# A change to a kernel

A Trainium2 kernel in raw Bass. Each change is traced through the code before it is run; then its result is given, and at the end why.

## The inputs

The reference program's inputs, by name, type and shape:

~~~text
x: float32 [32, 64, 1024]
cond_512: float32 [32, 128]
L0_cond_weights: float32 [4, 64, 64, 3]
L0_cond_biases: float32 [4, 64]
L0_cond_mod_w: float32 [4, 64, 128]
L0_cond_mod_b: float32 [4, 64]
L0_ffn_A: float32 [8, 16, 1024]
L0_ffn_B: float32 [8, 1024, 16]
L0_ffn_Wr: float32 [8, 1024]
L0_ffn_br: float32 [8]
L1_cond_weights: float32 [4, 64, 64, 3]
L1_cond_biases: float32 [4, 64]
L1_cond_mod_w: float32 [4, 64, 128]
L1_cond_mod_b: float32 [4, 64]
L1_ffn_gate: float32 [8, 16]
L1_ffn_kernel: float32 [1024, 1024]
L1_ffn_bias: float32 [1024]
L1_ffn_lora_A: float32 [16, 32, 1024]
L1_ffn_lora_B: float32 [16, 1024, 32]
L1_ffn_lora_A_shared: float32 [32, 1024]
L1_ffn_lora_B_shared: float32 [1024, 32]
L2_cond_weights: float32 [4, 64, 64, 3]
L2_cond_biases: float32 [4, 64]
L2_cond_mod_w: float32 [4, 64, 128]
L2_cond_mod_b: float32 [4, 64]
L2_ffn_base_W: float32 [1024, 1024]
L2_ffn_gate_W: float32 [28, 1024]
L2_ffn_lora_A: float32 [28, 8, 1024]
L2_ffn_lora_B: float32 [28, 1024, 8]
L3_cond_weights: float32 [4, 64, 64, 3]
L3_cond_biases: float32 [4, 64]
L3_cond_mod_w: float32 [4, 64, 128]
L3_cond_mod_b: float32 [4, 64]
L3_ffn_W: float32 [1024, 1024]
L3_ffn_b: float32 [1024]
L3_ffn_A: float32 [1024, 32]
L3_ffn_Bmat: float32 [32, 1024]
L3_ffn_LiMEs: float32 [8, 32]
~~~

## The kernel

This version passes the check below. Parts that the changes do not touch are left out, as marked.

~~~python
from contextlib import ExitStack
import concourse.bass as bass
from concourse import mybir
F32 = mybir.dt.float32
F32R = mybir.dt.float32r
U32 = mybir.dt.uint32
ACT = mybir.ActivationFunctionType
ALU = mybir.AluOpType
AX_X = mybir.AxisListType.X
RMAX = bass.bass_isa.ReduceOp.max
ds = bass.ds
LAYERS = 4
P = 128
B, C, L = 32, 64, 1024
M = L // 2
PAIRS = B // 2
GROUPS = PAIRS // 2
KB = L // P
STYLE = 128
TAPS = 3
CONV_SCALE = 1.0 / float((C * TAPS ** 2) ** 0.5)
DEMOD_EPS = 1e-8
S0, G1, G2, G3, DS, CB, BT1, BT2, BT3, BX = range(10)
NMOD = 10
WIN = 4
EDGE_OPS = 10
EDGE_GROUPS = ((0, 4), (4, 12), (16, 16))
EDGE_SETS = len(EDGE_GROUPS)
EDGE_MOST = 16
EDGE_STEPS = {0: 1, 3: 2}
HELD = 14
PROJ_W = (136, 64, 252, 32)
Z_OPS = (5, 0, 16, 0)
def build(nc, a, out):
    ctx = ExitStack()
    with ctx:
        def sb(name, shape, dt=F32, stack=ctx):
            return stack.enter_context(nc.sbuf_tensor(name, shape, dt))
        def sem(name):
            return ctx.enter_context(nc.semaphore(name))
        def f(t):
            return t.bitcast(F32)
        xs = nc.dram_tensor("x_state", (B, C, 2, M), F32, kind="Internal").ap()
        xs_rows = xs.rearrange("(n s) c h m -> n (s c) (h m)", s=2)
        xs_conv = xs.rearrange("(n s) c h m -> h n c s m", s=2)
        xs_edge = xs.rearrange("b c h m -> h c b m")
        x_rows = a["x"].rearrange("(n s) c l -> n (s c) l", s=2)
        x_conv = a["x"].rearrange("(n s) c l -> n c s l", s=2)
        x_edge = a["x"].rearrange("b c l -> c b l")
        mixed_a_dram = nc.dram_tensor("mixed_a_dram", (GROUPS, P, KB * 32), F32, kind="Internal").ap()
        mixed_b_dram = nc.dram_tensor("mixed_b_dram", (GROUPS, 32, L), F32, kind="Internal").ap()
        out_rows = out.rearrange("(n s) c l -> n (s c) l", s=2)
        kernel_cols = a["L1_ffn_kernel"].rearrange("(b p h) (s n) -> h s p b n", h=2, p=P, s=8)
        with ExitStack() as area:
            nat_0 = sb("nat_0", [P, 8, P], stack=area)
            nat_s = sb("nat_s", [P, 8, P], stack=area)
            mix_in = [sb(f"mix_in_{m}", [P, 4 * L], stack=area) for m in "ab"]
            mixed = [sb(f"mixed_{m}", [P, GROUPS, 256], stack=area) for m in "ab"]
            gate_rep = sb("gate_rep", [P, GROUPS], stack=area)
            gate_own = sb("gate_own", [P, 8], stack=area)
            gate_mat = sb("gate_mat", [P, 8, GROUPS], stack=area)
        with ExitStack() as area:
            x_last = sb("x_last", [P, HELD, L], stack=area)
            zp_st = sb("zp_st", [3 * 32, B * C], F32R, stack=area)
            w_T = sb("w_T", [P, P], stack=area)
            route = sb("route", [P, 9, P], stack=area)
            d_slice = sb("d_slice", [P, PAIRS, 8], stack=area)
            col = sb("col", [P, 4, PAIRS], stack=area)
            maxes = sb("maxes", [P, 8], stack=area)
            limes_of = sb("limes_of", [P, PAIRS, 96], stack=area)
        w_hi = sb("w_hi", [P, KB, L], F32R)
        w_lo = sb("w_lo", [P, KB, L], F32R)
        gu_hi, gu_lo = (sb(f"gu_{r}", [P, 2, TAPS, C], F32R) for r in ("hi", "lo"))
        fb_hi, fb_lo = (sb(f"fb_{r}", [P, 2, WIN, C], F32R) for r in ("hi", "lo"))
        with ExitStack() as area:
            e_all = sb("e_all", [C, 2, EDGE_MOST, 2, 4], stack=area)
            e_x = sb("e_x", [C, EDGE_MOST, 18], stack=area)
            e_h = sb("e_h", [C, EDGE_MOST, 16], stack=area)
            e_z = sb("e_z", [P, EDGE_MOST, 14], stack=area)
            e_z2 = sb("e_z2", [P, EDGE_MOST, 12], stack=area)
        mod_w_nat = sb("mod_w_nat", [C, 4, STYLE])
        wsq_nat = sb("wsq_nat", [C, 4, C])
        wsq_T = sb("wsq_T", [C, 4, 2, C])
        with ExitStack() as area:
            mod_w_T = sb("mod_w_T", [STYLE, 4, 2, C], stack=area)
            var = sb("var", [P, 4, B], stack=area)
            std = sb("std", [P, 4, B], stack=area)
            newton = sb("newton", [P, 4, B], stack=area)
            scaled = sb("scaled", [P, 2, TAPS, C], stack=area)
            down_nat = sb("down_nat", [P, TAPS, 2, C], stack=area)
            first_nat = sb("first_nat", [P, 4, C], stack=area)
        x_hi = sb("x_hi", [P, 2, M + 2], F32R)
        x_lo = sb("x_lo", [P, 2, M + 2], F32R)
        with ExitStack() as area:
            wsq_up = sb("wsq_up", [P, 4, C * TAPS], stack=area)
            wsq_tmp = wsq_up[0:C]
            up_nat = wsq_up[C:P].rearrange("p a b -> p (a b)")[:, 0:8 * C].rearrange("p (j h c) -> p j h c", j=4, h=2)
            pair_sum = sb("pair_sum", [P, 2, 2, C], stack=area)
        x_in = sb("x_in", [P, 2, M])
        y_nat = [sb(f"y_nat{q}", [P, M]) for q in range(2)]
        y_hi = sb("y_hi", [P, KB, P], F32R)
        y_lo = sb("y_lo", [P, KB, P], F32R)
        ident = sb("ident", [P, P])
        w_nat = sb("w_nat", [P, 4, C * TAPS])
        mod_b_col = sb("mod_b_col", [P, 4])
        bias_col = sb("bias_col", [P, 4])
        style_nat = sb("style_nat", [B, STYLE])
        up_st = sb("up_st", [P, TAPS, 2, C])
        mid_nat = sb("mid_nat", [P, TAPS, P])
        first_hi, first_lo = (sb(f"first_{r}", [P, 2, P], F32R) for r in ("hi", "lo"))
        mid_hi, mid_lo = (sb(f"mid_{r}", [P, 2, 2, C], F32R) for r in ("hi", "lo"))
        up_hi, up_lo = (sb(f"up_{r}", [P, 6, C], F32R) for r in ("hi", "lo"))
        down_T = sb("down_T", [P, TAPS, C])
        mid_T = sb("mid_T", [P, TAPS, P])
        first_T = sb("first_T", [C, TAPS, 2, C])
        style_T = sb("style_T", [STYLE, B])
        s_all = sb("s_all", [P, 4, B])
        s_sq = sb("s_sq", [P, 4, B])
        d_all = sb("d_all", [P, 4, B])
        bias_v = sb("bias_v", [P, 2, B])
        mods = sb("mods", [P, NMOD, B])
        up_bias = sb("up_bias", [P, B, 12])
        mods_pair = sb("mods_pair", [P, 2, NMOD, 2])
        xp_hi = sb("xp_hi", [P, 2, M + 4], F32R)
        xp_lo = sb("xp_lo", [P, 2, M + 4], F32R)
        end_f = sb("end_f", [C, EDGE_MOST])
        end_hi, end_lo = (sb(f"end_{r}", [C, B, 2], F32R) for r in ("hi", "lo"))
        filt = [sb(f"filt{q}", [P, WIN, 2, 2, C], F32R) for q in range(2)]
        x_res = sb("x_res", [P, 2, L])
        kernel_in = x_in[:].rearrange("p s n -> p (s n)").rearrange("p (k n) -> p k n", k=KB)
        e_first = sb("e_first", [C, 2, EDGE_GROUPS[0][1], 2, 4])
        e_y = sb("e_y", [P, B, 2, 2])
        def e_in(g):
            return (e_first if g == 0 else e_all)[:, :, 0:EDGE_GROUPS[g][1]]
        def e_in_nat(g):
            n = EDGE_GROUPS[g][1]
            t = (e_first if g == 0 else e_all)[:].rearrange("p a b e m -> p (a b e m)")
            return t[:, 0:16 * n].rearrange("p (b e w) -> p b e w", b=n, e=2)
        with ExitStack() as area:
            proj_0 = sb("proj_0", [P, KB, PROJ_W[0]], stack=area)
            y_f = sb("y_f", [P, KB, P], stack=area)
            with ExitStack() as inner:
                nat_b = sb("nat_b", [P, 8, 224], stack=inner)
            bm_raw = sb("bm_raw", [96, L], stack=area)
            to_anchor = sb("to_anchor", [P, P], stack=area)
            limes_rep = sb("limes_rep", [P, 32], stack=area)
            own = sb("own", [P, PAIRS], stack=area)
            odd = sb("odd", [P, 1], stack=area)
            limes_T = sb("limes_T", [32, 8], stack=area)
        proj_hi = sb("proj_hi", [P, KB, max(PROJ_W)], F32R)
        proj_lo = sb("proj_lo", [P, KB, max(PROJ_W)], F32R)
        tail_hi = sb("tail_hi", [P, 2, L], F32R)
        tail_lo = sb("tail_lo", [P, 2, L], F32R)
        proj_raw = sb("proj_raw", [P, KB, C])
        tail_raw = sb("tail_raw", [C + 1, L])
        z_sb = sb("z_sb", [P, 256])
        z_small = sb("z_small", [P, 160])
        zt_hi = sb("zt_hi", [P, 2, P], F32R)
        zt_lo = sb("zt_lo", [P, 2, P], F32R)
        ones = sb("ones", [P, 28])
        two_ones = sb("two_ones", [C + 2, P], F32R)
        router_b = sb("router_b", [P, 8])
        limes = sb("limes", [8, 32])
        h_slice = sb("h_slice", [P, PAIRS, 8])
        raw = sb("raw", [P, 4, L])
        stage = raw[:, 0:2, :]
        x_nat = raw[:, 0:2, :]
        x_out = raw[:, 2:4, :]
        bm_st = tail_lo[0:96, 1]
        zt_nat = raw[0:96, 2:4, :].rearrange("p a b -> p (a b)")
        ps = ctx.enter_context(nc.psum_tensor("ps", [P, 8, 512], F32))
        names = """first_loaded prep_loaded style_loaded ident_ready conv_forms forms_T forms_out s_pe sq_ready d_pe
            var_ready std_ready bias_in bias_pe mods_ready pads_ready
            small_loaded narrow_pe wide_pe raw_act raw_dve shared_ready bias_row kernel_loaded kernel_act kernel_dve
            gate_loaded gate_ready mix_pe mix_act mix_stored mixed_loaded mixed_act mixed_dve base_act base_dve nat_ready
            cleared sq_forms modw_T modw_out forms_hi
            fin_small fin_limes limes_pe limes_ready bm_act bm_ready fin_pe fin_dve fin_pool fin_act fin_m fin_hi fin_z fin_o fin_x fin_stored
            pe_t pe_y pe_b pe_p pe_k pe_z pe_zt pe_o pe_e
            act_g act_t act_f act_y act_x act_b act_p act_k act_z act_zt
            dve_mp dve_g dve_t dve_y dve_x dve_b dve_l dve_p dve_end dve_k dve_z dve_zt dve_o dve_e
            x_loaded e_loaded chain adapt_loaded adapt_act adapt_dve""".split()
        s = {n: sem(n) for n in names}
        filt_shifted = [sem(f"filt_shifted{q}") for q in range(2)]
        res_loaded = [sem(f"res_loaded{q}") for q in range(2)]
        stored = [sem(f"stored{q}") for q in range(2)]
        raw_loaded = [sem(f"raw_loaded{t}") for t in range(4)]
        mix_loaded = [sem(f"mix_loaded_{m}") for m in "ab"]
        fin_loaded = [sem(f"fin_loaded{n}") for n in range(HELD)]
        block = ctx.enter_context(nc.Block())
        def pid(l, k):
            return PAIRS * l + k
        def smp(l, k, q):
            return 2 * (PAIRS * l + k) + q + 1
        def edge_count(l, g, step):
            return EDGE_OPS * (EDGE_SETS * l + g) + step
        def edge_set(k):
            return sum(2 * k >= first for first, _ in EDGE_GROUPS) - 1
        def edge_stage(l, g, stage_no):
            return 4 * (EDGE_SETS * l + g) + stage_no
        def is_zero(k):
            return isinstance(k, int) and k == 0
        def w(l, name):
            return a[f"L{l}_{name}"]
        def cond_loaded(l):
            return (s["first_loaded"], 7 * 16) if l == 0 else (s["prep_loaded"], 7 * 16 * l)
        def load_cond_weights(eng, l):
            if l > 0:
                eng.wait_ge(s["mods_ready"], l)
            for h in range(2):
                r = slice(C * h, C * h + C)
                eng.dma_start(w_nat[r], w(l, "cond_weights").rearrange("i o c k -> o i (c k)")).then_inc(cond_loaded(l)[0], 16)
                eng.dma_start(mod_b_col[r], w(l, "cond_mod_b").rearrange("i c -> c i"),
                              allow_slow_non_contiguous=True).then_inc(cond_loaded(l)[0], 16)
        def load_cond_rest(eng, l):
            if l > 0:
                eng.wait_ge(s["dve_e"], edge_count(l, 0, 0))
                eng.wait_ge(s["pe_k"], pid(l - 1, PAIRS - 1) + 1)
            for h in range(2):
                eng.dma_start(bias_col[C * h:C * h + C], w(l, "cond_biases").rearrange("i c -> c i"),
                              allow_slow_non_contiguous=True).then_inc(cond_loaded(l)[0], 16)
            eng.dma_start(mod_w_nat[:], w(l, "cond_mod_w").rearrange("i c d -> c i d")).then_inc(cond_loaded(l)[0], 16)
        def sp_load_x(sp, l, k):
            if not (l == 0 and is_zero(k)):
                sp.wait_ge(s["dve_x"], 2 * pid(l, k))
            if l > 0 and is_zero(k):
                sp.wait_ge(s["forms_T"], l + 1)
            for h in range(2):
                r = slice(C * h, C * h + C)
                if l == 0:
                    sp.dma_start(x_nat[r, :, 0:L - h], x_conv[k][:, :, h:L]).then_inc(s["x_loaded"], 16)
                else:
                    sp.dma_start(x_in[r], xs_conv[h, k]).then_inc(s["x_loaded"], 16)
        def pool_load_edge(gp, l, g):
            first, count = EDGE_GROUPS[g]
            if g > 0:
                gp.wait_ge(s["mods_ready"], l + 1)
            if not (l == 0 and g == 0):
                gp.wait_ge(s["dve_e"], edge_count(l, g - 1, 2))
            if l == 0:
                for side in range(2):
                    gp.dma_start(e_in_nat(g)[:, :, side, :],
                                 x_edge[:, first:first + count, side * (L - 8):side * (L - 8) + 8]).then_inc(s["e_loaded"], 16)
                return
            for q in range(2):
                gp.wait_ge(stored[q], 16 * (GROUPS * (l - 1) + (first + count) // 4 + 1))
            for h in range(2):
                for side in range(2):
                    gp.dma_start(e_in(g)[:, h, :, side, :],
                                 xs_edge[h, :, first:first + count, side * (M - 4):side * (M - 4) + 4]).then_inc(s["e_loaded"], 16)
        def edge_loads(l, g):
            return 32 * (g + 1) if l == 0 else 32 * EDGE_SETS + 64 * (EDGE_SETS * (l - 1) + g + 1)
        def sp_shift_filter(sp, l, k):
            for q in range(2):
                sp.wait_ge(s["dve_k"], smp(l, k, q))
                t = f(filt[q][:])
                sp.dma_start(t[0:C, 1:WIN, :, 1, :], t[C:P, 0:WIN - 1, :, 0, :]).then_inc(filt_shifted[q], 16)
                sp.dma_start(t[C:P, :, :, 1, :], t[0:C, :, :, 0, :]).then_inc(filt_shifted[q], 16)
        def load_residual(sp, l, i, j):
            sp.wait_ge(stored[j], 16 * (i + GROUPS * l + 1))
            sp.dma_start(x_res[:, j, :], (x_rows if l == 0 else xs_rows)[2 * i + j]).then_inc(res_loaded[j], 16)
        def store_x(sp, l, i, j):
            sp.wait_ge(s["dve_o"], pid(l, 2 * i + j) + 2)
            sp.dma_start(xs_rows[2 * i + j], (x_out if l == 0 else x_res)[:, j, :]).then_inc(stored[j], 16)
        def sp_step(sp, l, i, j, more, load_next):
            n = 2 * i + j
            load_residual(sp, l, i, j)
            if more and load_next:
                sp_load_x(sp, l, n + 3)
            if l == 0 and load_next and j == 1:
                load_kernel(sp, i + 2)
            if l == 1 and j == 0 and more:
                load_mixed_a(sp, i + 1)
            if more:
                sp_shift_filter(sp, l, n + 2)
            if l == 1 and j == 1 and more:
                load_mixed_b(sp, i + 1)
            if l + 1 == LAYERS and not more:
                return
            store_x(sp, l, i, j)
        def sp_drain(sp, l):
            i = GROUPS - 1
            load_residual(sp, l, i, 0)
            store_x(sp, l, i, 0)
            load_residual(sp, l, i, 1)
            sp_load_x(sp, l + 1, 0)
            sp_load_x(sp, l + 1, 1)
            sp_shift_filter(sp, l + 1, 0)
            store_x(sp, l, i, 1)
            sp_load_x(sp, l + 1, 2)
            sp_shift_filter(sp, l + 1, 1)
        def act_root(act, l):
            act.wait_ge(s["var_ready"], l + 1)
            nc.scalar.activation(std[:], var[:], ACT.Sqrt).then_inc(s["std_ready"], 1)
        def act_filter_in(act, l, k, par):
            act.wait_ge(s["dve_mp"], pid(l, k) + 1)
            if not (l == 0 and is_zero(k)):
                act.wait_ge(s["pe_b"], pid(l, k))
            for q in range(2):
                nc.scalar.activation(gu_hi[:, q], down_T[:], ACT.Copy,
                                     scale=mods_pair[:, par, G3, q:q + 1]).then_inc(s["act_g"], 1)
        def act_halves(act, l, k, par):
            act.wait_ge(s["pe_b"], pid(l, k) + 1)
            for q in range(2):
                nc.scalar.activation(fb_hi[:, q], halves_ps[:, q], ACT.Copy,
                                     scale=mods_pair[:, par, G2, q:q + 1]).then_inc(s["act_b"], 1)
        def act_split_x(act, l, k, par):
            act.wait_ge(s["x_loaded"], 32 * (pid(l, k) + 1))
            if not (l == 0 and is_zero(k)):
                act.wait_ge(s["pe_p"], smp(l, k - 1, 1))
            for q in range(2):
                nc.scalar.activation(x_hi[:, q, 1:M + 1], x_part(l, q), ACT.Copy,
                                     scale=mods_pair[:, par, S0, q:q + 1]).then_inc(s["act_x"], 1)
        def x_part(l, q):
            return x_in[:, q] if l > 0 else x_nat[:, q, 0:L - 1:2]
        def act_first(act, l, k, q, par):
            act.wait_ge(s["pe_p"], smp(l, k, q))
            nc.scalar.activation(xp_hi[:, q, 1:M + 1], ps[:, 3 + 2 * q, :], ACT.Identity,
                                 bias=mods_pair[:, par, BX, q:q + 1]).then_inc(s["act_p"], 1)
        def act_filter(act, l, k, par):
            act.wait_ge(s["pe_k"], pid(l, k) + 1)
            if not (l == 0 and is_zero(k)):
                act.wait_ge(s["pe_y"], smp(l, k - 1, 1))
            for q in range(2):
                nc.scalar.activation(filt[q][:, :, 0, 0, :], filter_ps[:, q], ACT.Copy,
                                     scale=mods_pair[:, par, G1, q:q + 1]).then_inc(s["act_k"], 1)
        def act_y(act, l, k, q, par):
            act.wait_ge(s["pe_y"], smp(l, k, q))
            nc.scalar.activation(y_nat[q][:], ps[:, 6 + q, :], ACT.Identity, bias=mods_pair[:, par, CB, q:q + 1],
                                 scale=mods_pair[:, par, DS, q:q + 1]).then_inc(s["act_y"], 1)
        def act_split_y(act, l, k):
            for q in range(2):
                src = ps[:, 3 + 2 * q, :].rearrange("p (b c) -> p b c", c=C)
                act.wait_ge(s["pe_t"], smp(l, k, q))
                if l > 0:
                    nc.scalar.activation(y_hi[:, :, C * q:C * q + C], src, ACT.Copy).then_inc(s["act_t"], 1)
                if l == 0:
                    nc.scalar.activation(y_f[:, :, C * q:C * q + C], src, ACT.Copy).then_inc(s["act_f"], 1)
        def whole_y(n, q):
            return smp(0, n, q)
# ... lines 340 to 427 left out
        def link(dve, ins):
            links[0] += 1
            ins.then_inc(s["chain"], 1)
            dve.wait_ge(s["chain"], links[0])
        def tap(t, i, k):
            return t[:, i, :].rearrange("p (c k) -> p c k", k=TAPS)[:, :, k]
        def dve_prep_sq(dve, l):
            v = nc.vector
            dve.wait_ge(*cond_loaded(l))
            link(dve, v.tensor_tensor(wsq_tmp, w_nat[0:C], w_nat[0:C], ALU.mult))
            v.tensor_reduce(wsq_nat[:].rearrange("p i c -> p (i c)"),
                            wsq_tmp.rearrange("p i (c k) -> p (i c) k", k=TAPS), AX_X, ALU.add).then_inc(s["sq_forms"], 1)
# ... lines 440 to 480 left out
        def copy_modw(copy, l):
            for h in range(2):
                copy(mod_w_T[:, :, h, :], ps[:, 2, 0:4 * C].rearrange("p (i c) -> p i c", c=C))
                last = copy(wsq_T[:, :, h, :], ps[0:C, 2, 4 * C:8 * C].rearrange("p (i c) -> p i c", c=C))
            if l == 0:
                last = copy(style_T[:], ps[:, 4, 4 * C:4 * C + B])
            return last
# ... lines 488 to 496 left out
        def act_copy(dst, src):
            return nc.scalar.activation(dst, src, ACT.Copy)
        def act_prep_modw(act, l):
            act.wait_ge(s["modw_T"], l + 1)
            copy_modw(act_copy, l).then_inc(s["modw_out"], 1)
        def act_prep_conv(act, l):
            if l == 0:
                act.wait_ge(s["cleared"], 1)
            act.wait_ge(s["forms_T"], l + 1)
            copy_conv(act_copy).then_inc(s["forms_hi"], 1)
        def dve_prep_lower(dve, l):
            v = nc.vector
            dve.wait_ge(s["forms_hi"], l + 1)
            v.tensor_tensor(up_lo[:, 1:5, :], up_T, f(up_hi[:, 1:5, :]), ALU.subtract)
            for w in range(2):
                last = v.tensor_tensor(first_lo[:, w, :], first_of[w], f(first_hi[:, w, :]), ALU.subtract)
            last.then_inc(s["forms_out"], 1)
# ... lines 514 to 520 left out
        def dve_prep_var(dve, l):
            v = nc.vector
            dve.wait_ge(s["d_pe"], l + 1)
            v.tensor_scalar(var[:], ps[:, 4, 4 * B:8 * B].rearrange("p (c b) -> p c b", b=B), CONV_SCALE ** 2, DEMOD_EPS,
                            ALU.mult, ALU.add).then_inc(s["var_ready"], 1)
# ... lines 526 to 547 left out
        def dve_prep_bias(dve, l):
            v = nc.vector
            dve.wait_ge(s["bias_pe"], 2 * l + 1)
            link(dve, v.tensor_tensor(bias_v[:, 0], bias_cols[0], mods[:, G3], ALU.mult))
            v.tensor_tensor(bias_v[:, 0], bias_v[:, 0], mods[:, BT3], ALU.add).then_inc(s["bias_in"], 1)
# ... lines 553 to 561 left out
        DVE_PREP = (dve_prep_sq, dve_prep_forms, dve_prep_blurred, dve_prep_s, dve_prep_var, dve_prep_mods,
                    dve_prep_lower, dve_prep_bias, dve_prep_bias_out)
        def dve_mods_pair(dve, l, k, par):
            if l > 0 or not isinstance(k, int):
                dve.wait_ge(s["act_y"], smp(l, k - 2, 1))
            nc.vector.tensor_copy(mods_pair[:, par], mods[:, :, ds(2 * k, 2)]).then_inc(s["dve_mp"], 1)
            dve.wait_ge(s["dve_mp"], pid(l, k) + 1)
        def dve_filter_in(dve, l, k, par):
            for q in range(2):
                dve.wait_ge(s["act_g"], smp(l, k, q))
                nc.vector.scalar_tensor_tensor(gu_lo[:, q], down_T[:], mods_pair[:, par, G3, q:q + 1], f(gu_hi[:, q]),
                                               ALU.mult, ALU.subtract).then_inc(s["dve_g"], 1)
        def dve_halves(dve, l, k, par):
            dve.wait_ge(s["act_b"], smp(l, k, 1))
            for q in range(2):
                nc.vector.scalar_tensor_tensor(fb_lo[:, q], halves_ps[:, q], mods_pair[:, par, G2, q:q + 1], f(fb_hi[:, q]),
                                               ALU.mult, ALU.subtract).then_inc(s["dve_b"], 1)
        def dve_split_x(dve, l, k, par, samples=(0, 1)):
            for q in samples:
                dve.wait_ge(s["act_x"], smp(l, k, q))
                nc.vector.scalar_tensor_tensor(x_lo[:, q, 1:M + 1], x_part(l, q), mods_pair[:, par, S0, q:q + 1],
                                               f(x_hi[:, q, 1:M + 1]), ALU.mult, ALU.subtract).then_inc(s["dve_x"], 1)
# ... lines 584 to 591 left out
        def dve_filter(dve, l, k, par):
            dve.wait_ge(s["act_k"], smp(l, k, 1))
            for q in range(2):
                nc.vector.scalar_tensor_tensor(filt[q][:, :, 1, 0, :], filter_ps[:, q],
                                               mods_pair[:, par, G1, q:q + 1], f(filt[q][:, :, 0, 0, :]),
                                               ALU.mult, ALU.subtract).then_inc(s["dve_k"], 1)
        def dve_y(dve, l, g, k, q, par):
            dve.wait_ge(s["act_y"], smp(l, k, q))
            dve.wait_ge(s["dve_e"], edge_count(l, g, EDGE_OPS))
            ends = y_nat[q][:].rearrange("p (a b) -> p a b", b=2)[:, 0:M // 2:M // 2 - 1, :]
            nc.vector.tensor_copy(ends.unsqueeze(1), e_y[:, ds(2 * k + q, 1)]).then_inc(s["dve_y"], 1)
# ... lines 603 to 605 left out
            def mod(m, rows, width):
                return mods[rows, m, b0:b0 + n].unsqueeze(2).to_broadcast([rows.stop - rows.start, n, width])
            def done(ins, step, wait=True):
                ins.then_inc(s["dve_e"], 1)
                if wait:
                    dve.wait_ge(s["dve_e"], edge_count(l, g, step))
# ... lines 612 to 649 left out
        def dve_y_lower(dve, l, n):
            for q in range(2):
                c = slice(C * q, C * q + C)
                dve.wait_ge(s["act_t"], smp(l - 1, n, q))
                src = ps[:, 3 + 2 * q, :].rearrange("p (b c) -> p b c", c=C)
                nc.vector.tensor_tensor(y_lo[:, :, c], src, f(y_hi[:, :, c]), ALU.subtract).then_inc(s["dve_t"], 1)
# ... lines 656 to 793 left out
        def mm3(out, st, mv, first, last, **kw):
            for t, (x0, x1) in enumerate(((0, 0), (1, 0), (0, 1))):
                ins = nc.tensor.matmul(out, st[x0], mv[x1], start=first and t == 0, stop=last and t == 2, **kw)
            return ins
# ... lines 798 to 824 left out
        def pe_prep_s(pe, l):
            pe.wait_ge(s["modw_out"], l + 1)
            for c in range(4):
                last = nc.tensor.matmul(ps[:, 4, B * c:B * c + B], mod_w_T[:, c].rearrange("p h c -> p (h c)"), style_T[:],
                                        start=True, stop=True)
            last.then_inc(s["s_pe"], 1)
        def pe_prep_norms(pe, l):
            pe.wait_ge(s["sq_ready"], l + 1)
            for c in range(4):
                last = nc.tensor.matmul(ps[:, 4, B * (4 + c):B * (5 + c)], wsq_T[:, c].rearrange("p h c -> p (h c)"), s_sq[0:C, c],
                                        start=True, stop=True)
            last.then_inc(s["d_pe"], 1)
# ... lines 837 to 848 left out
        PE_PREP = (pe_prep_modw, pe_prep_s, pe_prep_norms, pe_prep_conv) + tuple(
# ... lines 850 to 872 left out
        def pe_halves(pe, l, k):
            pe.wait_ge(s["dve_g"], smp(l, k, 1))
            for t in range(2):
                last = mm3(halves_ps[:, :, t:t + TAPS, :], [m[:, t].rearrange("p h c -> p (h c)") for m in (mid_hi, mid_lo)],
                           [g[:] for g in (gu_hi, gu_lo)], t == 0, True, skip_group_check=True)
            last.then_inc(s["pe_b"], 1)
        def pe_first(pe, l, k, q):
            pe.wait_ge(s["dve_x"], smp(l, k, q))
            for w in range(2):
                last = mm3(ps[:, 3 + 2 * q, :], [t[:, w] for t in (first_hi, first_lo)],
                           [x[:, q, w:w + M] for x in (x_hi, x_lo)], w == 0, w == 1)
            last.then_inc(s["pe_p"], 1)
        def pe_filter(pe, l, k):
            pe.wait_ge(s["dve_b"], smp(l, k, 1))
            for n, (b0, u0) in enumerate(((1, 0), (0, 0), (1, 1), (0, 1), (1, 2))):
                last = mm3(filter_ps[:, :, u0:u0 + 2, :], [t[:, n:n + 2].rearrange("p t c -> p (t c)") for t in (up_hi, up_lo)],
                           [t[:, :, b0:b0 + 3:2, :] for t in (fb_hi, fb_lo)], n == 0, True, skip_group_check=True)
            last.then_inc(s["pe_k"], 1)
# ... lines 891 to 1068 left out
        def kb_cols(t, kb):
            return t[:, (kb // 2) * 2 * P + kb % 2:(kb // 2 + 1) * 2 * P:2]
        def natural(t):
            return t.rearrange("p (h m) -> p m h", h=2)
        def raw_count(l, t):
            return 16 * (2 * (l - 2) + t // 4 + 1)
        def ffn_load(act, l):
            def small(dst, src):
                act.dma_start(dst, src).then_inc(s["small_loaded"], 16)
# ... lines 1078 to 1087 left out
            if l == 2:
# ... lines 1089 to 1091 left out
                small(raw[96:124, 3], w(2, "ffn_gate_W"))
                la = w(2, "ffn_lora_A").rearrange("e r d -> (e r) d")
                small(raw[:, 2], la[0:P])
                small(raw[0:96, 3], la[P:224])
                for ob in range(8):
                    small(nat_b[:, ob, :].rearrange("p (e r) -> p e r", r=8),
                          w(2, "ffn_lora_B")[:, P * ob:P * ob + P, :].rearrange("e o r -> o e r"))
            if l == 3:
                act.wait_ge(s["wide_pe"], WIDE_DONE[2])
# ... lines 1101 to 1109 left out
        SMALL_LOADS = (4, 3, 11, 7)
        shared_a = nat_b[0:32].rearrange("p o c -> p (o c)")[:, 768:768 + L]
        shared_b = nat_b[:].rearrange("p o c -> p (o c)")[:, 0:512].rearrange("p (o c) -> p o c", c=C)
        def small_count(l):
            return 16 * sum(SMALL_LOADS[:l + 1])
        def load_wide(eng, l, t):
            eng.dma_start(raw[:, t % 4, :], w(l, "ffn_base_W" if l == 2 else "ffn_W")[P * t:P * t + P, :]) \
                .then_inc(raw_loaded[t % 4], 16)
        def load_kernel(sp, e):
            sp.wait_ge(s["kernel_dve"], 2 * e + 1)
            if is_zero(e):
                sp.wait_ge(s["forms_T"], 1)
            for h in range(2):
                sp.dma_start(kernel_in[:, h:KB:2], kernel_cols[h, e]).then_inc(s["kernel_loaded"], 16)
        def kernel_half(t, e, half):
            return t[:, 4 * half:4 * half + 4].rearrange("p k (h m) -> p k m h", h=2)[:, :, ds(C * e, C), :]
        def kernel_in_half(half):
            return kernel_in[:, 4 * half:4 * half + 4].rearrange("p k (m h) -> p k m h", h=2)
        def split_kernel_act(act, e, half):
            act.wait_ge(s["kernel_loaded"], 32 * e + 32)
            act.wait_ge(s["mix_stored"], 5 * 16)
            nc.scalar.activation(kernel_half(w_hi, e, half), kernel_in_half(half), ACT.Copy).then_inc(s["kernel_act"], 1)
        def split_kernel_dve(dve, e, half):
            dve.wait_ge(s["kernel_act"], 2 * e + half + 1)
            nc.vector.tensor_tensor(kernel_half(w_lo, e, half), kernel_in_half(half),
                                    f(kernel_half(w_hi, e, half)), ALU.subtract).then_inc(s["kernel_dve"], 1)
        NARROW_PARTS = (5, 0, 8, 1)
        WIDE_PARTS = (0, 0, 16, 16)
        def part_count(l, n):
            return sum(NARROW_PARTS[:l]) + sum(WIDE_PARTS[:l]) + n + 1
# ... lines 1140 to 1167 left out
        WIDE_BANKS = (3, 5, 0, 1)
        WIDE_DONE = (0, 0, 24, 40)
        def wide_part(l, n):
            ob, half = n // 2, n % 2
            hi, lo = (t[:, 4 * half:4 * half + 4, :].rearrange("p k (h m) -> p k m h", h=2)[:, :, C * ob:C * ob + C, :] for t in (w_hi, w_lo))
            return hi, lo, ps[:, WIDE_BANKS[n % 4], :].rearrange("p (k m h) -> p k m h", k=4, h=2)
        def turned(l, n):
            return WIDE_DONE[l - 1] + (8 if l == 2 else 0) + n + 1
        def act_part(part):
            nc.scalar.activation(part[0], part[2], ACT.Copy).then_inc(s["raw_act"], 1)
        def dve_part(dve, l, n, part):
            dve.wait_ge(s["raw_act"], part_count(l, n))
            nc.vector.tensor_tensor(part[1], part[2], f(part[0]), ALU.subtract).then_inc(s["raw_dve"], 1)
        def act_narrow_0(act):
            act.wait_ge(s["narrow_pe"], 1)
            for part in narrow_parts(0):
                act_part(part)
        def regroup_0(dve):
            dve.wait_ge(s["small_loaded"], small_count(0))
            nc.vector.tensor_copy(nat_s[:].rearrange("p s (h r) -> p s h r", h=8),
                                  nat_0[:].rearrange("p h (s r) -> p s h r", s=8)).then_inc(s["nat_ready"], 1)
        def dve_narrow_0(dve):
            for n, part in enumerate(narrow_parts(0)):
                if part[1] is None:
                    dve.wait_ge(s["raw_act"], part_count(0, n))
                    dve.sem_inc(s["raw_dve"], 1)
                    continue
                dve_part(dve, 0, n, part)
        def pe_narrow_0(pe):
            tr = nc.tensor.transpose
            pe.wait_ge(s["small_loaded"], small_count(0))
            pe.wait_ge(s["nat_ready"], 1)
            for kb in range(KB):
                b, c = (0, 1, 6)[kb // 3], 136 * (kb % 3)
                tr(ps[:, b, c:c + P], kb_cols(raw[:, 2], kb), ident[:])
                tr(ps[:, b, c + P:c + P + 8], kb_cols(tail_raw[0:8], kb), ident[0:8, 0:8])
            for t in range(8):
                last = tr(ps[:, (7, 5)[t // 4], P * (t % 4):P * (t % 4) + P], nat_s[:, t], ident[:])
            last.then_inc(s["narrow_pe"], 1)
        def pe_narrow(pe, l, half):
            if l != 2:
                return
            tr = nc.tensor.transpose
            if half == 0:
                pe.wait_ge(s["small_loaded"], small_count(2))
                pe.wait_ge(s["dve_p"], smp(2, 0, 1))
            for r in range(4 * half, 4 * half + 4):
                bank = WIDE_BANKS[r % 4]
                if r == 2:
                    pe.wait_ge(s["dve_o"], pid(2, 0) + 1)
                if r >= 4:
                    pe.wait_ge(s["raw_dve"], part_count(2, r - 4))
                if half == 1:
                    for kb in (2 * r - 8, 2 * r - 7):
                        c = 252 * (kb % 2)
                        tr(ps[:, bank, c:c + P], kb_cols(raw[:, 2], kb), ident[:])
                        last = tr(ps[:, bank, c + P:c + 252], kb_cols(raw[0:124, 3], kb), ident[0:124, 0:124])
                else:
                    blk, rows = ((0, P), (1, 96))[r // 2]
                    for ob in range(4 * (r % 2), 4 * (r % 2) + 4):
                        last = tr(ps[0:rows, bank, P * (ob % 4):P * (ob % 4) + P], nat_b[:, ob, P * blk:P * blk + rows], ident[:])
                last.then_inc(s["wide_pe"], 1)
        def act_narrow(act, l, half):
            parts = narrow_parts(l)
            if l == 2:
                for r in range(4 * half, 4 * half + 4):
                    act.wait_ge(s["wide_pe"], r + 1)
                    act_part(parts[r])
                if half == 1:
                    for ob in (2, 3):
                        load_wide(act, 2, ob)
            if l == 3 and half == 0:
                act.wait_ge(s["small_loaded"], small_count(3))
                nc.scalar.activation(proj_hi[:, :, 0:32], proj_raw[:, :, 0:32], ACT.Copy).then_inc(s["adapt_act"], 1)
                act_part(parts[0])
        def dve_narrow(dve, l, half):
            parts = narrow_parts(l)
            if l == 2:
                for r in range(4 * half, 4 * half + 4):
                    dve_part(dve, l, r, parts[r])
            if l == 3 and half == 0:
                dve.wait_ge(s["adapt_act"], GROUPS + 1)
                nc.vector.tensor_tensor(proj_hi[:, :, 32:C], proj_raw[:, :, 0:32], f(proj_hi[:, :, 0:32]),
                                        ALU.subtract).then_inc(s["adapt_dve"], 1)
                dve_part(dve, l, 0, parts[0])
        def pe_wide(pe, l):
            for n in range(WIDE_PARTS[l]):
                ob, half = n // 2, n % 2
                if half == 0:
                    pe.wait_ge(raw_loaded[ob % 4], raw_count(l, ob))
                if l == 3 and n == 0:
                    pe.wait_ge(s["dve_p"], smp(3, 0, 1))
                if l == 3 and n == 2:
                    pe.wait_ge(s["dve_o"], pid(3, 0) + 1)
                if l == 2 or n >= 4:
                    pe.wait_ge(s["raw_dve"], part_count(l, NARROW_PARTS[l] + n - 4))
                for k in range(4):
                    last = nc.tensor.transpose(ps[:, WIDE_BANKS[n % 4], P * k:P * k + P], kb_cols(raw[:, ob % 4], 4 * half + k), ident[:])
                last.then_inc(s["wide_pe"], 1)
            if WIDE_PARTS[l]:
                pe.wait_ge(s["raw_dve"], part_count(l, NARROW_PARTS[l] + 15))
            if l == 3:
                pe.wait_ge(s["adapt_dve"], GROUPS + 1)
        def act_wide(act, l):
            for n in range(WIDE_PARTS[l]):
                act.wait_ge(s["wide_pe"], turned(l, n))
                act_part(wide_part(l, n))
                if n % 2 == 1 and n // 2 < 4:
                    load_wide(act, l, n // 2 + 4)
        def dve_wide(dve, l):
            for n in range(WIDE_PARTS[l]):
                dve_part(dve, l, NARROW_PARTS[l] + n, wide_part(l, n))
        def pe_shared(pe):
            tr = nc.tensor.transpose
            pe.wait_ge(s["small_loaded"], small_count(1))
            pe.wait_ge(s["dve_o"], pid(1, 0) + 1)
            for kb in range(KB):
                tr(ps[:, 5, 32 * kb:32 * kb + 32], kb_cols(shared_a, kb), ident[0:32, 0:32])
            for ob in range(8):
                last = tr(ps[0:C, ob // 4, P * (ob % 4):P * (ob % 4) + P], shared_b[:, ob], ident[:])
            last.then_inc(s["narrow_pe"], 1)
            pe.wait_ge(s["shared_ready"], 1)
            pe.wait_ge(s["kernel_dve"], 2 * GROUPS + 1)
        def dve_shared(dve):
            v = nc.vector
            v.memset(f(zt_hi[C:C + 1, 0]), 1.0)
            v.memset(f(zt_lo[C:C + 1, 0]), 0.0)
            dve.wait_ge(s["narrow_pe"], 2)
            v.tensor_copy(proj_raw[:, :, 32:64], ps[:, 5, 0:256].rearrange("p (k r) -> p k r", r=32))
            for half in range(2):
                last = v.tensor_copy(tail_raw[32:64, 512 * half:512 * half + 512], ps[32:64, half, :])
            last.then_inc(s["shared_ready"], 1)
            dve.wait_ge(s["adapt_act"], 1)
            v.tensor_tensor(proj_hi[:, :, C:2 * C], proj_raw[:], f(proj_hi[:, :, 0:C]), ALU.subtract).then_inc(s["adapt_dve"], 1)
            dve.wait_ge(s["base_act"], 1)
            for rows in (slice(32, C), slice(C, C + 1)):
                v.tensor_tensor(natural(tail_lo[rows, 0]), tail_raw[rows, :].rearrange("p (m h) -> p m h", h=2),
                                f(natural(tail_hi[rows, 0])), ALU.subtract)
        def act_shared(act):
            act.wait_ge(s["small_loaded"], small_count(1))
            act.wait_ge(s["shared_ready"], 1)
            act.wait_ge(s["adapt_loaded"], 16)
            nc.scalar.activation(proj_hi[:, :, 0:C], proj_raw[:], ACT.Copy).then_inc(s["adapt_act"], 1)
            for rows in (slice(32, C), slice(C, C + 1)):
                last = nc.scalar.activation(natural(tail_hi[rows, 0]), tail_raw[rows, :].rearrange("p (m h) -> p m h", h=2), ACT.Copy)
            last.then_inc(s["base_act"], 1)
        def load_gates(act):
            for c in range(8):
                act.dma_start(gate_rep[16 * c:16 * c + 16], w(1, "ffn_gate").rearrange("b n -> n b"),
                              allow_slow_non_contiguous=True).then_inc(s["gate_loaded"], 16)
        def load_adapters(sp):
            sp.dma_start(mix_in[0][:], w(1, "ffn_lora_A").rearrange("n (c r) d -> c n (r d)", c=8)).then_inc(mix_loaded[0], 16)
            sp.dma_start(mix_in[1][:], w(1, "ffn_lora_B").rearrange("n (c o) r -> c n (o r)", c=8)).then_inc(mix_loaded[1], 16)
        def gate_prep(dve):
            v = nc.vector
            link(dve, v.tensor_reduce(gate_own[:], ident[:].rearrange("p (c n) -> p c n", c=8), AX_X, ALU.add))
            dve.wait_ge(s["gate_loaded"], 8 * 16)
            v.tensor_tensor(gate_mat[:], gate_rep[:].unsqueeze(1).to_broadcast([P, 8, GROUPS]),
                            gate_own[:].unsqueeze(2).to_broadcast([P, 8, GROUPS]), ALU.mult).then_inc(s["gate_ready"], 1)
        def mix_pe(pe, t):
            if t == 0:
                pe.wait_ge(s["gate_ready"], 1)
            if t % 4 == 0:
                pe.wait_ge(mix_loaded[t // 4], 16)
            if t >= 2:
                pe.wait_ge(s["mix_act"], t - 1)
            for k in range(8):
                st = kb_cols(mix_in[0][:, L * t:L * t + L], k) if t < 4 else mix_in[1][:, P * (8 * (t - 4) + k):P * (8 * (t - 4) + k) + P]
                last = nc.tensor.matmul(ps[:, t % 2, 64 * k:64 * k + 64], st, gate_mat[:].rearrange("p c b -> p (c b)"),
                                        start=True, stop=True)
            last.then_inc(s["mix_pe"], 1)
        def mix_act(act, t):
            act.wait_ge(s["mix_pe"], t + 1)
            src = ps[:, t % 2, :].rearrange("p (k c b) -> p b k c", k=8, c=8)
            if t < 4:
                dst = mixed[0][:].rearrange("p b (k c r) -> p b k c r", k=KB, c=8)[:, :, :, :, t]
            else:
                dst = mixed[1][:].rearrange("p b (c s) -> p b s c", c=8)[:, :, 8 * (t - 4):8 * (t - 4) + 8, :]
            nc.scalar.activation(dst, src, ACT.Copy).then_inc(s["mix_act"], 1)
        def mix_store(sp):
            sp.wait_ge(s["mix_act"], 4)
            sp.dma_start(mixed_a_dram.rearrange("b p w -> p b w"), mixed[0][:]).then_inc(s["mix_stored"], 16)
            sp.wait_ge(s["mix_act"], 8)
            for q in range(4):
                sp.dma_start(mixed_b_dram[:, :, 256 * q:256 * q + 256].rearrange("b r w -> r b w"), mixed[1][32 * q:32 * q + 32]) \
                    .then_inc(s["mix_stored"], 16)
        def load_mixed_a(sp, g):
            if is_zero(g):
                sp.wait_ge(s["mix_stored"], 5 * 16)
            else:
                sp.wait_ge(s["adapt_dve"], g)
            sp.dma_start(proj_raw[:, :, 0:32], mixed_a_dram[g].rearrange("p (k r) -> p k r", r=32)).then_inc(s["adapt_loaded"], 16)
        def load_mixed_b(sp, g):
            if is_zero(g):
                sp.wait_ge(s["narrow_pe"], 1)
            else:
                sp.wait_ge(s["mixed_dve"], g)
            sp.dma_start(tail_raw[0:32, :], mixed_b_dram[g]).then_inc(s["mixed_loaded"], 16)
        def split_adapter_act(act, g):
            act.wait_ge(s["adapt_loaded"], 16 * g + 16)
            act.wait_ge(s["pe_zt"], pid(1, 2 * g))
            nc.scalar.activation(proj_hi[:, :, 0:32], proj_raw[:, :, 0:32], ACT.Copy).then_inc(s["adapt_act"], 1)
        def split_adapter_dve(dve, g):
            dve.wait_ge(s["adapt_act"], g + 1)
            nc.vector.tensor_tensor(proj_hi[:, :, C:C + 32], proj_raw[:, :, 0:32], f(proj_hi[:, :, 0:32]),
                                    ALU.subtract).then_inc(s["adapt_dve"], 1)
        def mixed_rows(t, h, raw):
            if raw:
                return t[0:32, :].rearrange("p (a h n) -> p h a n", a=2, h=2)[:, h]
            return t[0:32, 0, M * h:M * h + M].rearrange("p (n a) -> p a n", a=2)
        def split_mixed_act(act, g):
            act.wait_ge(s["mixed_loaded"], 16 * g + 16)
            act.wait_ge(s["pe_o"], pid(1, 2 * g))
            for h in range(2):
                last = nc.scalar.activation(mixed_rows(tail_hi, h, False), mixed_rows(tail_raw, h, True), ACT.Copy)
            last.then_inc(s["mixed_act"], 1)
        def split_mixed_dve(dve, g):
            dve.wait_ge(s["mixed_act"], g + 1)
            for h in range(2):
                last = nc.vector.tensor_tensor(mixed_rows(tail_lo, h, False), mixed_rows(tail_raw, h, True),
                                               f(mixed_rows(tail_hi, h, False)), ALU.subtract)
            last.then_inc(s["mixed_dve"], 1)
        def zc(l, n, step):
            return sum(PAIRS * x for x in Z_OPS[:l]) + Z_OPS[l] * n + step
        ZT_ROWS = ((P,), (64,), (P, 96), (32,))
        def act_route(act, l, n):
            if l == 0:
                act.wait_ge(s["dve_z"], zc(l, n, 2))
                nc.scalar.activation(z_small[:, 16:24], z_small[:, 0:8], ACT.Exp, bias=z_small[:, 8:9],
                                     accum_out=z_small[:, 9:10]).then_inc(s["act_z"], 1)
            if l == 2:
                act.wait_ge(s["dve_z"], zc(l, n, 3))
                nc.scalar.activation(z_small[:, 41:42], z_small[:, 40:41], ACT.Exp).then_inc(s["act_z"], 1)
        def act_tail_in(act, l, n):
            act.wait_ge(s["pe_zt"], pid(l, n) + 1)
            if l == 3:
                act.wait_ge(s["dve_zt"], pid(l, n))
                nc.scalar.activation(z_sb[0:32, 0:P], ps[32:C, 6, 0:P], ACT.Copy).then_inc(s["act_zt"], 1)
                return
            for b, rows in enumerate(ZT_ROWS[l]):
                last = nc.scalar.activation(zt_hi[0:rows, b, :], ps[0:rows, 6, P * b:P * b + P], ACT.Copy)
            last.then_inc(s["act_zt"], 1)
        def dve_route(dve, l, n):
            v = nc.vector
            def done(ins, step):
                ins.then_inc(s["dve_z"], 1)
                dve.wait_ge(s["dve_z"], zc(l, n, step))
            if l in (1, 3):
                return
            dve.wait_ge(s["pe_z"], pid(l // 2, n) + 1)
            if l == 0:
                done(v.tensor_tensor(z_small[:, 0:8], ps[:, 0, P:P + 8], router_b[:], ALU.add), 1)
                done(v.tensor_reduce(z_small[:, 8:9], z_small[:, 0:8], AX_X, ALU.max, negate=True), 2)
                dve.wait_ge(s["act_z"], n + 1)
                done(v.reciprocal(z_small[:, 10:11], z_small[:, 9:10]), 3)
                done(v.tensor_scalar(z_small[:, 11:12], z_small[:, 10:11], 16.0, None, ALU.mult), 4)
                done(v.scalar_tensor_tensor(z_sb[:, 0:P].rearrange("p (h r) -> p h r", h=8),
                                            ps[:, 0, 0:P].rearrange("p (h r) -> p h r", h=8), z_small[:, 11:12],
                                            z_small[:, 16:24].unsqueeze(2).to_broadcast([P, 8, 16]), ALU.mult, ALU.mult), 5)
            if l == 2:
                lg, first, second = z_small[:, 0:28], z_small[:, 32:33], z_small[:, 33:34]
                diff, e2, den, p1, p2, apart = (z_small[:, c:c + 1] for c in range(40, 46))
                above, equal, seen, keep = (z_small[:, c:c + 28] for c in (48, 76, 104, 132))
                v.tensor_copy(lg, ps[:, 6, 224:252]).then_inc(s["dve_z"], 1)
                done(v.max(z_small[:, 32:40], ps[:, 6, 224:252]), 2)
                done(v.tensor_tensor(diff, second, first, ALU.subtract), 3)
                done(v.tensor_scalar(above, lg, second, None, ALU.is_gt), 4)
                done(v.tensor_scalar(equal, lg, second, None, ALU.is_equal), 5)
                done(v.tensor_tensor_scan(seen, ones[:, 0:28], equal, 0.0, ALU.mult, ALU.add), 6)
                done(v.tensor_tensor(apart, first, second, ALU.is_gt), 7)
                done(v.tensor_scalar(keep, seen, apart, 2.0, ALU.add, ALU.is_le), 8)
                done(v.tensor_tensor(keep, keep, equal, ALU.mult), 9)
                dve.wait_ge(s["act_z"], PAIRS + n + 1)
                done(v.tensor_scalar(den, e2, 1.0, None, ALU.add), 10)
                done(v.reciprocal(den, den), 11)
                done(v.tensor_scalar(p1, den, 2.0, None, ALU.mult), 12)
                done(v.tensor_tensor(p2, e2, p1, ALU.mult), 13)
                done(v.tensor_scalar(above, above, p1, None, ALU.mult), 14)
                done(v.scalar_tensor_tensor(above, keep, p2, above, ALU.mult, ALU.add), 15)
                done(v.tensor_tensor(z_sb[:, 0:224].rearrange("p (e r) -> p e r", r=8),
                                     ps[:, 6, 0:224].rearrange("p (e r) -> p e r", r=8),
                                     above.unsqueeze(2).to_broadcast([P, 28, 8]), ALU.mult), 16)
        def dve_tail_in(dve, l, n):
            v = nc.vector
            dve.wait_ge(s["act_zt"], pid(l, n) + 1)
            if l == 3:
                for c in range(3):
                    last = v.tensor_tensor(zt_nat[32 * c:32 * c + 32, ds(P * n, P)], ps[0:32, 6, 0:P], z_sb[0:32, 0:P], ALU.add)
                last.then_inc(s["dve_zt"], 1)
                return
            for b, rows in enumerate(ZT_ROWS[l]):
                last = v.tensor_tensor(zt_lo[0:rows, b, :], ps[0:rows, 6, P * b:P * b + P], f(zt_hi[0:rows, b, :]), ALU.subtract)
            last.then_inc(s["dve_zt"], 1)
        def ffn_dve_out(dve, l, i, j):
            if l == 3:
                n = 2 * i + j
                nc.vector.tensor_copy(h_slice[:, ds(n, 1), :].rearrange("p a (m h) -> p (a h) m", h=2), ps[:, 0:2, 0:4])
        def pe_project(pe, l, i, j):
            mm = nc.tensor.matmul
            if l == 0:
                for kb in range(KB):
                    last = mm(ps[:, 0, 0:PROJ_W[l]], y_f[:, kb], proj_0[:, kb], start=kb == 0, stop=kb == KB - 1)
                last.then_inc(s["pe_z"], 1)
            if l == 1:
                if j == 0:
                    pe.wait_ge(s["adapt_dve"], i + 1)
                for kb in range(KB):
                    last = mm3(ps[0:C, 6, 0:P], [proj_hi[:, kb, 0:C], proj_hi[:, kb, C:2 * C]],
                               [t[:, kb] for t in (y_hi, y_lo)], kb == 0, kb == KB - 1)
                last.then_inc(s["pe_zt"], 1)
            if l == 2:
                for kb in range(KB):
                    last = mm3(ps[:, 6, 0:PROJ_W[l]], [t[:, kb] for t in (y_hi, y_lo)],
                               [t[:, kb, 0:PROJ_W[l]] for t in (proj_hi, proj_lo)], kb == 0, kb == KB - 1)
# ... lines 1482 to 1487 left out
        def pe_ffn(pe, l, n, h):
            if l == 0:
                return
            for kb in range(KB):
                mm3(ps[:, h, :], [t[:, kb] for t in (y_hi, y_lo)], [t[:, kb, M * h:M * h + M] for t in (w_hi, w_lo)],
                    kb == 0, False)
# ... lines 1494 to 1518 left out
        def join_bias(sp):
            sp.wait_ge(s["raw_dve"], part_count(3, 0))
            sp.dma_start(f(tail_hi[65:66, 0, :]), f(tail_lo[64:65, 0, :])).then_inc(s["bias_row"], 16)
# ... lines 1522 to 1531 left out
        def held_ready_act(act):
            act.wait_ge(s["fin_small"], 16 * 3)
            nc.scalar.activation(natural(bm_st), bm_raw[:].rearrange("p (m h) -> p m h", h=2), ACT.Copy,
                                 scale=0.5).then_inc(s["bm_act"], 1)
        def held_ready_pe(pe):
            nc.tensor.transpose(ps[0:32, 2, 0:8], limes[:], ident[0:8, 0:8]).then_inc(s["limes_pe"], 1)
        def load_bmat(sp):
            for k in range(3):
                sp.dma_start(bm_raw[32 * k:32 * k + 32], w(3, "ffn_Bmat")).then_inc(s["fin_small"], 16)
        def load_limes(gp):
            gp.wait_ge(s["raw_dve"], part_count(3, 0))
            for n in range(PAIRS):
                gp.dma_start(limes_rep[8 * n:8 * n + 8], w(3, "ffn_LiMEs")).then_inc(s["fin_limes"], 16)
# ... lines 1545 to 1566 left out
            def per(t):
                return t.rearrange("p (n e) -> p n e", e=8)
            def bc(c):
                return col[:, c].unsqueeze(2).to_broadcast([P, PAIRS, 8])
# ... lines 1571 to 1591 left out
            def weigh(t):
                c = slice(512 * t, 512 * t + 512)
                dve.wait_ge(s["fin_pe"], 3 + t)
                v.tensor_tensor(zt_nat[:, c], zt_nat[:, c], ps[0:96, 4 + t, :], ALU.mult).then_inc(s["fin_m"], 1)
            def lower(t):
                c = slice(512 * t, 512 * t + 512)
                dve.wait_ge(s["fin_hi"], t + 1)
                v.tensor_tensor(zp_st[32:64, c], zt_nat[32:64, c], f(zp_st[32:64, c]), ALU.subtract).then_inc(s["fin_z"], 1)
# ... lines 1600 to 1623 left out
        def held_out(n):
            return x_last[:, n - 2] if n > 1 else raw[:, n]
# ... lines 1626 to 1634 left out
        def final_pool(gp):
            gp.wait_ge(s["fin_dve"], 1)
            gp.partition_all_reduce(maxes[:, 4:6], maxes[:, 2:4], P, RMAX).then_inc(s["fin_pool"], 1)
# ... lines 1638 to 1871 left out
def kernel(**inputs):
# ... lines 1873 to 1877 left out
    for name in inputs:
        arr = np.ascontiguousarray(inputs[name])
        arrays["in_" + name] = arr
        args[name] = nc.dram_tensor("in_" + name, arr.shape, mybir.dt.from_np(arr.dtype), kind="ExternalInput").ap()
    out = nc.dram_tensor("out_x", (B, C, L), F32, kind="ExternalOutput").ap()
# ... lines 1883 to 1886 left out
~~~

## The check

Each version is built for the chip and then run in the instruction-level simulator with its race detector on. The run must end, and the outputs must be finite and agree with the reference within bounds. A version can fail by a data race, a semaphore race, a deadlock, NaN or inf, wrong values, a read of memory that it has not written, or a refusal by the build. The simulator fills memory that was never written with NaN and refuses most reads of bytes that still belong to an earlier tile.

## Change 1, to the kernel above

~~~diff
--- before.py
+++ after.py
@@ -184,7 +184,7 @@
         res_loaded = [sem(f"res_loaded{q}") for q in range(2)]
         stored = [sem(f"stored{q}") for q in range(2)]
         raw_loaded = [sem(f"raw_loaded{t}") for t in range(4)]
-        mix_loaded = [sem(f"mix_loaded_{m}") for m in "ab"]
+        mix_loaded = [sem(f"mix_loaded{t}") for t in range(8)]
         fin_loaded = [sem(f"fin_loaded{n}") for n in range(HELD)]
         block = ctx.enter_context(nc.Block())
         def pid(l, k):
@@ -1316,8 +1316,12 @@
                 act.dma_start(gate_rep[16 * c:16 * c + 16], w(1, "ffn_gate").rearrange("b n -> n b"),
                               allow_slow_non_contiguous=True).then_inc(s["gate_loaded"], 16)
         def load_adapters(sp):
-            sp.dma_start(mix_in[0][:], w(1, "ffn_lora_A").rearrange("n (c r) d -> c n (r d)", c=8)).then_inc(mix_loaded[0], 16)
-            sp.dma_start(mix_in[1][:], w(1, "ffn_lora_B").rearrange("n (c o) r -> c n (o r)", c=8)).then_inc(mix_loaded[1], 16)
+            for t in range(4):
+                sp.dma_start(mix_in[0][:, L * t:L * t + L], w(1, "ffn_lora_A").rearrange("n (c r) d -> r c n d", c=8)[t]) \
+                    .then_inc(mix_loaded[t], 16)
+            rows_b = w(1, "ffn_lora_B").rearrange("n (c t o) r -> t c n (o r)", c=8, t=4)
+            for t in range(4):
+                sp.dma_start(mix_in[1][:, L * t:L * t + L], rows_b[t]).then_inc(mix_loaded[4 + t], 16)
         def gate_prep(dve):
             v = nc.vector
             link(dve, v.tensor_reduce(gate_own[:], ident[:].rearrange("p (c n) -> p c n", c=8), AX_X, ALU.add))
@@ -1327,8 +1331,7 @@
         def mix_pe(pe, t):
             if t == 0:
                 pe.wait_ge(s["gate_ready"], 1)
-            if t % 4 == 0:
-                pe.wait_ge(mix_loaded[t // 4], 16)
+            pe.wait_ge(mix_loaded[t], 16)
             if t >= 2:
                 pe.wait_ge(s["mix_act"], t - 1)
             for k in range(8):
~~~

### Trace

1. The diff in its order.
 - Hunk 1: `mix_loaded` grows from two semaphores (`mix_loaded_a`, `mix_loaded_b`) to eight, `mix_loaded0` to `mix_loaded7`.
 - Hunk 2: `load_adapters` replaces two whole-buffer DMAs into `mix_in[0]` and `mix_in[1]` ([128, 4096] fp32 each) with eight DMAs of [128, 1024], each incrementing its own semaphore.
 - Hunk 3: `mix_pe` waits on `mix_loaded[t]` for every t, in place of `mix_loaded[t // 4]` at t = 0 and 4. Tiles, banks and matmul operands are unchanged.

2. Hunk 1: do six more semaphores overflow the chip? By line, the `names` string holds 10 + 6 + 10 + 11 + 5 + 16 + 9 + 10 + 14 + 6 = 97. The lists add `filt_shifted` 2, `res_loaded` 2, `stored` 2, `raw_loaded` 4, `mix_loaded` 8 and `fin_loaded` 14, which is 32. The total is 129, against 256 per core in the Trainium skill's overview. Is a name repeated? `mix_loaded{t}` differs from `mixed_loaded`, and no other string makes `mix_loaded0`. There is room, and no clash.

3. Hunk 2, the A half: shapes. The old source `"n (c r) d -> c n (r d)", c=8` filled 128 partitions by 4096 columns. `gate_rep[16 * c:16 * c + 16]` sets n = 16, and 8 × 16 = 128 partitions. `mix_act` writes r with `[:, :, :, :, t]` for t below 4, so r = 4 and d = 1024, matching the reads of `L * t`. The new view `"n (c r) d -> r c n d"` is (4, 8, 16, 1024), and `[t]` leaves (8, 16, 1024). The destination `mix_in[0][:, L * t:L * t + L]` is [128, 1024]. Both sides hold 131072 elements per DMA. The pairing of an (8, 16, N) source with a [128, N] destination is the form that the old line used, with N = 4096.

4. The A half: placement. In the old layout, element (n, c, r, d) went to partition 16c + n, column 1024r + d. In the new one, trip t = r writes partition 16c + n, column 1024t + d.
 - t = 0: columns 0 to 1023, rows 4c of the weight.
 - t = 2: columns 2048 to 3071, rows 4c + 2.
 - t = 3: columns 3072 to 4095, rows 4c + 3.
 All 4096 columns are covered once, with the same values as before.

5. Hunk 2, the B half. The old view `"n (c o) r -> c n (o r)"` with c = 8 has 4096 columns. `mixed_b_dram` is (GROUPS, 32, L), so r = 32 and the row axis is 1024, giving o = 128. The new `"n (c t o) r -> t c n (o r)", c=8, t=4` has o = 32, so (o r) = 1024 and each `rows_b[t]` is (8, 16, 1024). The old column is 32·o_full + r with o_full = 32t + o, that is 1024t + 32o + r. The new destination offset is `L * t` with inner column 32o + r. These agree at t = 0 (rows 0 to 31 of each c), t = 2 (64 to 95) and t = 3 (96 to 127). Grouping (o r) joins adjacent axes, so each run is 4 KiB contiguous in DRAM.

6. Are the new DMAs legal? The destination takes its partitions from dim 0 and has a contiguous second dim, with start offsets in multiples of 4096 bytes. The source inner run is contiguous, so no slow access is requested. The 128 rows per DMA stay far below the 65,535 descriptors per engine in the Trainium skill's DMA page. `load_adapters` adds no wait to `sp`, so it cannot block on anything new.

7. Hunk 3: does every matmul wait for the bytes it reads? `mix_pe` takes `st` from `kb_cols(mix_in[0][:, L * t:L * t + L], k)` for t below 4, which is exactly chunk t, signalled on `mix_loaded[t]`. For t from 4, it takes columns `P * (8 * (t - 4) + k)`.
 - t = 4, k = 0: columns 0 to 127, chunk 0, `mix_loaded[4]`.
 - t = 5, k = 7: 128 × 15 = 1920 to 2047, chunk 1 (1024 to 2047), `mix_loaded[5]`.
 - t = 7, k = 7: 128 × 31 = 3968 to 4095, chunk 3, `mix_loaded[7]`.
 The writer increments `mix_loaded[4 + t]` with its own t in 0 to 3, so indices 4 to 7 correspond. No trip reads into a neighbour's chunk.

8. Could a wait pass before the data has landed? Eight DMAs can be in flight on one queue, and the Trainium skill's DMA page warns that two in-flight DMAs sharing a semaphore can satisfy each other's threshold. Here each semaphore receives 16 from one DMA in the printed code and is waited for at 16, the full count. Completion in any order is harmless: if chunk 3 lands before chunk 1, PE still holds on `mix_loaded[1]`. The semaphore suspicion is answered by the one-to-one indexing.

9. Do later owners of these bytes lose an ordering? The first area is released, so `w_hi`, `w_lo` and `x_last` may lie over `mix_in`. The printed first write of `w_hi` by the kernel split, `split_kernel_act`, has `act.wait_ge(s["mix_stored"], 5 * 16)`. `mix_store` issues its second set after `mix_act` reaches 8, `mix_act` at trip t waits for `mix_pe` t + 1, and PE at trip t has waited for `mix_loaded[t]`. Hence all eight loads and all reads precede that write. The old chain went through two loads; the new one passes through eight.

10. Does removing the t % 4 wait drop anything? At t = 0 the wait on chunk 0 no longer covers chunks 1 to 3, but trips 1 to 3 each carry their own. At t = 4 the same holds for B. `gate_ready` and `s["mix_act"], t - 1` remain: at t = 2 PE waits for 1, and at t = 7 for 6, so banks 0 and 1 keep their reuse guard. Each bank is still drained by ACT before PE rewrites it.

11. Before the loads, are the destination bytes free? The new DMAs write the same total range at the same call. The call sites of `load_adapters` and `mix_pe` are in left-out lines. Those lines could name `mix_loaded` as well, but every printed use (declaration, `load_adapters`, `mix_pe`) is consistent, and index 0 or 1 would remain valid in the longer list.

12. Weighing. The riskiest new access is the PE read of `mix_in[1]` in trips 5 to 7 while other chunks are still arriving. `pe.wait_ge(mix_loaded[t], 16)` paired with `.then_inc(mix_loaded[4 + t], 16)` closes it, and the column maps of steps 4 and 5 keep the values. No printed line gives a fault, and the remaining doubt is an unseen use of the old semaphores. The forecast is a pass.

Verdict before the run: it passes the check (chance of passing: 92 in 100).

### Result

The version passed the check. It also gave the right result on a Trainium2 chip.

## Why change 1 passed

A near version failed with a semaphore race:

~~~text
SemaphoreRace: PE (I-6517) waits for semaphore $207 mix_loaded_a >= 16, which can be met by SP (I-61) (incremented it to 16) and also by SP (I-64) (incremented it to 64): on hardware the wait may pass after either.
~~~

From that version to this one:

~~~diff
--- before.py
+++ after.py
@@ -185,5 +185,5 @@
         stored = [sem(f"stored{q}") for q in range(2)]
         raw_loaded = [sem(f"raw_loaded{t}") for t in range(4)]
-        mix_loaded = [sem(f"mix_loaded_{m}") for m in "ab"]
+        mix_loaded = [sem(f"mix_loaded{t}") for t in range(8)]
         fin_loaded = [sem(f"fin_loaded{n}") for n in range(HELD)]
         block = ctx.enter_context(nc.Block())
@@ -1319,8 +1319,8 @@
             for t in range(4):
                 sp.dma_start(mix_in[0][:, L * t:L * t + L], w(1, "ffn_lora_A").rearrange("n (c r) d -> r c n d", c=8)[t]) \
-                    .then_inc(mix_loaded[0], 16)
+                    .then_inc(mix_loaded[t], 16)
             rows_b = w(1, "ffn_lora_B").rearrange("n (c t o) r -> t c n (o r)", c=8, t=4)
             for t in range(4):
-                sp.dma_start(mix_in[1][:, L * t:L * t + L], rows_b[t]).then_inc(mix_loaded[1], 16)
+                sp.dma_start(mix_in[1][:, L * t:L * t + L], rows_b[t]).then_inc(mix_loaded[4 + t], 16)
         def gate_prep(dve):
             v = nc.vector
@@ -1332,5 +1332,5 @@
             if t == 0:
                 pe.wait_ge(s["gate_ready"], 1)
-            pe.wait_ge(mix_loaded[t // 4], 16 * (t % 4 + 1))
+            pe.wait_ge(mix_loaded[t], 16)
             if t >= 2:
                 pe.wait_ge(s["mix_act"], t - 1)
~~~

The riskiest point is the set of four DMAs per adapter that `load_adapters` issues on one queue with no wait between them, while PE consumes chunk by chunk. It holds because each chunk has its own semaphore: `.then_inc(mix_loaded[t], 16)` and `.then_inc(mix_loaded[4 + t], 16)` are each matched by `pe.wait_ge(mix_loaded[t], 16)`. Only one DMA can raise the semaphore that a trip waits on, and 16 is its full count.

The near version kept two semaphores and waited `16 * (t % 4 + 1)`. Its message says that PE (I-6517), waiting for `mix_loaded_a >= 16`, could be met by SP (I-61), which brought it to 16, and by SP (I-64), which brought it to 64. These are likely the loads of chunks 0 and 3, the first and last of the four.

The deciding rule comes from the message, and the Trainium skill's DMA page supports it: DMAs are not FIFO in completion, and two in flight on one semaphore can fill each other's count, so one semaphore is needed per in-flight slot that is waited for on its own.

The values hold because chunk t covers columns 1024t to 1024t + 1023, which are the columns trip t (or 4 + t) reads.

The trace in hindsight. The forecast was right. Step 8 decided it: one DMA per semaphore, waited for at the full 16, with the shared-semaphore hazard named; the near version's message confirms that hazard. Steps 4, 5 and 7 fix the layout.

The count in step 2 agrees with the printed lines of the `names` string: 10, 6, 10, 11, 5, 16, 9, 10, 14 and 6 make 97, and with the 32 in the lists the total is 129, far below 256.

Steps 11 and 12 left call sites in unprinted lines open; the pass settles them.

To carry over. When one DMA is split into several in flight on a queue, check that each piece a consumer waits for separately has its own semaphore, waited for at the full 16, and that each piece's columns are those the consumer reads.
